# A change to a kernel

A Trainium2 kernel in raw Bass. Each change is traced through the code before it is run; then its result is given, and at the end why.

## The inputs

The reference program's inputs, by name, type and shape:

~~~text
x: float32 [4, 256, 256]
ctx_512: float32 [4, 256, 64]
g_xattn: float32 [2]
g_ffn: float32 [2]
L0_xattn_W_k: float32 [64, 64]
L0_xattn_b_k: float32 [64]
L0_xattn_ln_gamma: float32 [256]
L0_xattn_ln_beta: float32 [256]
L0_ffn_router_w: float32 [8, 256]
L0_ffn_gate_w: float32 [8, 688, 256]
L0_ffn_up_w: float32 [8, 688, 256]
L0_ffn_down_w: float32 [8, 256, 688]
L1_xattn_W: float32 [1, 128]
L1_xattn_b: float32 [1]
L1_ffn_gate_w: float32 [15, 256]
L1_ffn_w1: float32 [15, 176, 256]
L1_ffn_w2: float32 [15, 256, 176]
L1_ffn_w3: float32 [15, 176, 256]
L1_ffn_sw1: float32 [176, 256]
L1_ffn_sw2: float32 [256, 176]
L1_ffn_sw3: float32 [176, 256]
~~~

## The kernel

This version passes the check below. Parts that the changes do not touch are left out, as marked.

~~~python
import concourse.bass as bass
from concourse import mybir
from contextlib import ExitStack
P = 128
B, N, H, D = 4, 256, 256, 64
T = B * N
NT = T // P
KH = H // P
E0, F0 = 8, 688
E1, F1 = 15, 176
SHARED = 0
def most_tiles(experts):
    return min(experts * (T // P), (2 * T + (P - 1) * experts) // P)
S0, S1 = most_tiles(E0), most_tiles(E1)
KF0 = [(j, min(P, F0 - j * P)) for j in range(-(-F0 // P))]
KF1 = [(j, min(P, F1 - j * P)) for j in range(-(-F1 // P))]
CH0 = F0 // 2
GU0, GU1 = KH * 2 * F0, KH * 2 * F1
WD0, WD1 = len(KF0) * H, len(KF1) * H
GUALL = E0 * GU0
WDALL = E0 * WD0
def second_weights():
    had_gu = had_dn = 0
    for k in range(1, E0):
        gu, dn = min(E1 + 1, k * GU0 // GU1), min(E1 + 1, k * WD0 // WD1)
        if gu > had_gu or dn > had_dn:
# ... lines 27 to 39 stand in the diff
RING = 4
M_CTX = 0
M_WK = M_CTX + T
M_WJ = M_WK + D
M_WI = M_WJ + P
M_ALL = M_WI + 1
M_ROWS = 80
V_GAMMA, V_BETA, V_GX, V_GF = 0, N, 2 * N, 2 * N + 2
V_ALL = 2 * N + 4
LN_EPS = 1e-5
SIM_EPS = 1e-6
# ... lines 51 to 57 stand in the diff
    rows = nc.dram_tensor("rows", (T, H), fp32).ap()
    results = nc.dram_tensor("results", (2 * T + S1 * P, H), fp32).ap()
    rows_t = rows.rearrange("(i p) h -> p i h", p=P)
    results_t = results[0:2 * T, :].rearrange("(i p k) h -> p i (k h)", p=P, k=2)
    x_t = x.rearrange("(i p) h -> p i h", p=P)
    out_t = out.rearrange("(i p) h -> p i h", p=P)
    ctx = ExitStack()
    with ctx:
        def sb(name, shape, dt=fp32):
            return ctx.enter_context(nc.sbuf_tensor(name, shape, dt))
        def sem(name):
            return ctx.enter_context(nc.semaphore(name))
        wgu = sb("wgu", [P, GUALL])
        wdn = sb("wdn", [P, WDALL])
        xs = sb("xs", [P, NT, H])
        xn = sb("xn", [P, NT, H])
        edge = sb("edge", [P, NT, H])
        small_sb = sb("small_sb", [M_ROWS, M_ALL])
        vec_sb = sb("vec_sb", [P, V_ALL])
        router_sb = sb("router_sb", [P, KH, E0 + E1])
        cf = sb("cf", [P, C_ALL])
        ch = sb("ch", [P, H_ALL], fp16)
        gamma16 = sb("gamma16", [P, N])
        tg = sb("tg", [P, 4])
        edge_c = sb("edge_c", [P, 2])
        lower = sb("lower", [P, 2 * T])
        kvT = lower[0:D, 0:T]
        kv = sb("kv", [P, NT, D])
        half_si = sb("half_si", [P, NT])
        half_b = sb("half_b", [P, NT])
        pT = sb("pT", [P, 2, H])
        oT = lower[0:D, T:2 * T].rearrange("p (i n) -> p i n", n=P)
        z = sb("z", [P, 4, N])
        e = sb("e", [P, 2, N])
        st = sb("st", [P, NT, 6])
        mv = sb("mv", [P, NT, 2])
        ve = sb("ve", [P, NT])
        rs = sb("rs", [P, NT])
        mx = sb("mx", [P, NT])
        nmx = sb("nmx", [P, NT])
        sm = sb("sm", [P, NT])
        rc = sb("rc", [P, NT])
        cc = sb("cc", [P, NT])
        off = sb("off", [P, NT])
        x_in = sb("x_in", [P, RING, H])
        xT = sb("xT", [P, 2, H])
        th = sb("th", [P, F0])
        hh = sb("hh", [P, F0])
        hT = sb("hT", [P, len(KF0) * P])
# ... lines 107 to 115 stand in the diff
        xnT = wgu[:, free + 2 * NT * H:free + 3 * NT * H].rearrange("p (i h) -> p i h", h=H)
        psum = [ctx.enter_context(nc.psum_tensor(f"bank{i}", [P, 512], fp32)) for i in range(8)]
        ident = cf[:, C_ID:C_ID + P]
        x_here = [sem(f"x_here{i}") for i in range(B)]
        small_here, vec_here, router_here = sem("small_here"), sem("vec_here"), sem("router_here")
        const_here, constb_here = sem("const_here"), sem("constb_here")
        w0_here = [sem(f"w0_here{i}") for i in range(E0)]
        w1_here = [sem(f"w1_here{i}") for i, _ in enumerate(second_weights())]
        out_stored = sem("out_stored")
        kvT_done, kv_done, kvT_copied, kv_copied = sem("kvT_done"), sem("kv_done"), sem("kvT_copied"), sem("kv_copied")
        gates_done = sem("gates_done")
        p_var, p_rstd, p_ready = sem("p_var"), sem("p_rstd"), sem("p_ready")
        pT_done, pT_copied = sem("pT_done"), sem("pT_copied")
        oT_done, oT_copied, sim_done = sem("oT_done"), sem("oT_copied"), sem("sim_done")
        s_var, s_rstd, s_terms, s_read, z_scaled = (
            sem("s_var"), sem("s_rstd"), sem("s_terms"), sem("s_read"), sem("z_scaled"))
        gamma_ready, z_ready, exp_done = sem("gamma_ready"), sem("z_ready"), sem("exp_done")
        dve_step = sem("dve_step")
        first_scaled, first_added = sem("first_scaled"), sem("first_added")
        x2_var, x2_rstd = sem("x2_var"), sem("x2_rstd")
        mix_ready, mixed = sem("mix_ready"), sem("mixed")
        half_shared, gu_copied, z_copied, z_added = (
            sem("half_shared"), sem("gu_copied"), sem("z_copied"), sem("z_added"))
# ... lines 139 to 147 stand in the diff
                most = LARGEST.get(name, S1)
                if name == "scmp":
                    kept[name] = lower[:, 0:most]
                elif name in STAY:
                    kept[name] = sb("route_" + name, [P, most], dt)
                else:
                    flat = lower[:, filled[0]:filled[0] + most]
                    filled[0] += most
                    kept[name] = flat if dt == fp32 else flat.bitcast(dt)
            size = 1
            for x in shape:
                size *= x
            flat = kept[name][:, 0:size]
            if len(shape) == 1:
                return flat
            if len(shape) == 2:
                return flat.rearrange("p (a b) -> p a b", b=shape[1])
            return flat.rearrange("p (a b c) -> p a b c", b=shape[1], c=shape[2])
        class Mixture:
            def __init__(m, n, experts, tiles, kf, chunk, ahead):
                m.split = 4 if n == 0 else 1
                m.n, m.E, m.S, m.kf, m.ahead = n, experts, tiles, kf, ahead
# ... lines 170 to 176 stand in the diff
                m.logits_done, m.picked = sem(f"logits_done{n}"), sem(f"picked{n}")
                m.shifted, m.exps = sem(f"shifted{n}"), sem(f"exps{n}")
                m.ranks_done = sem(f"ranks_done{n}")
                m.onehots_ready, m.inverse_done = sem(f"onehots_ready{n}"), sem(f"inverse_done{n}")
                m.tokens_ready, m.targets_ready = sem(f"tokens_ready{n}"), sem(f"targets_ready{n}")
                m.experts_ready = sem(f"experts_ready{n}")
                m.rows_stored = sem(f"rows_stored{n}")
                m.x_loaded = [sem(f"x_loaded{n}{r}") for r in range(RING)]
                m.xT_done, m.xT_copied = sem(f"xT_done{n}"), sem(f"xT_copied{n}")
                m.gu_done, m.th_done, m.h_made = sem(f"gu_done{n}"), sem(f"th_done{n}"), sem(f"h_made{n}")
                m.hT_done = sem(f"hT_done{n}")
                m.hT_copied_a, m.hT_copied_v = sem(f"hT_copied_a{n}"), sem(f"hT_copied_v{n}")
                m.y_done, m.y_copied = sem(f"y_done{n}"), sem(f"y_copied{n}")
                m.y_stored = [sem(f"y_stored{n}{r}") for r in range(RING)]
                m.y_here = [sem(f"y_here{n}{b}") for b in range(B)]
                m.x_new = sem(f"x_new{n}")
# ... lines 193 to 207 stand in the diff
        def steps(eng, step, total, full):
            for s in range(RING):
                step(s, s)
            groups = full // RING
            with eng.Fori(1, groups) as j:
                for r in range(RING):
                    step(j * RING + r, r)
            for s in range(RING * groups, total):
                step(s, s % RING)
        def landed(n, r):
            return n * (16 // RING) + (16 - 16 // RING * r)
        def since(eng, semaphore, value):
            if not isinstance(value, int) or value > 0:
                eng.wait_ge(semaphore, value)
        def below(s, limit):
# ... lines 223 to 226 left out
        def _(sp):
            for b in range(B):
                sp.dma_start(xs[:, 2 * b:2 * b + 2, :], x_t[:, 2 * b:2 * b + 2, :]).then_inc(x_here[b], 16)
            sp.dma_start(router_sb[:], router).then_inc(router_here, 16)
            sp.dma_start(ch[:], const_h).then_inc(constb_here, 16)
# ... lines 232 to 236 left out
            for m in mix:
                for b in range(B):
                    sp.wait_ge(m.xn_ready, 2 * b + 2)
                    sp.dma_start(rows_t[:, 2 * b:2 * b + 2, :], xn[:, 2 * b:2 * b + 2, :]).then_inc(m.rows_stored, 16)
                if m is mix[0]:
                    for n, (k, gu_a, gu_z, dn_a, dn_z) in enumerate(second_weights()):
# ... lines 243 to 253 left out
                for r in range(RING):
                    last = (m.S - 1 - r) // RING * RING + r
                    sp.wait_ge(m.y_stored[r], landed(last, r))
                for b in range(B):
# ... lines 258 to 264 left out
        def _(pool):
            minus_half = cf[:, C_NH:C_NH + 1].to_broadcast([P, 2])
# ... lines 267 to 271 left out
            def scale_z(i):
                pool.wait_ge(s_read, i + 1)
                nc.gpsimd.tensor_tensor(z[:, i % 4, :], z[:, i % 4, :], gamma16[:], ALU.mult).then_inc(z_scaled, 1)
            for b in range(B):
# ... lines 276 to 278 left out
            for b in range(B):
# ... lines 280 to 283 left out
                if b + 1 < B:
                    rstd(b + 1, s_var, s_rstd)
            rstd(B - 1, mix[0].var, mix[0].rstd)
            def gather(m, t):
                nc.gpsimd.indirect_dma_start(
                    out=x_in[:, t % RING, :], out_offset=None, in_=rows,
                    in_offset=bass.IndirectOffsetOnAxis(ap=m.tok[:, t:t + 1], axis=0)).then_inc(m.x_loaded[t % RING], 16)
            def scatter(m, s):
                nc.gpsimd.indirect_dma_start(
                    out=results, out_offset=bass.IndirectOffsetOnAxis(ap=m.dst[:, s:s + 1], axis=0),
                    in_=y_sb[:, s % RING, :], in_offset=None).then_inc(m.y_stored[s % RING], 16)
            def ready_to_gather(m):
                pool.wait_ge(m.tokens_ready, 1)
                pool.wait_ge(m.rows_stored, 16 * B)
            def exchange(m, begun, extra):
# ... lines 299 to 303 left out
                for s in range(m.S):
                    if s + lead < m.S:
# ... lines 306 to 311 left out
            def finish_edge(s):
                if s < RING:
                    for i in range(2 * s, 2 * s + 2):
                        pool.wait_ge(edge_th, i + 1)
                        nc.gpsimd.tensor_scalar(edge[:, i, :], edge[:, i, :], edge_c[:, 0:1], edge_c[:, 0:1],
                                                ALU.mult, ALU.add).then_inc(edge_ready, 1)
            ready_to_gather(mix[0])
            exchange(mix[0], 0, finish_edge)
            def add_first(b):
                for i in (2 * b, 2 * b + 1):
                    pool.wait_ge(first_scaled, i - 1)
                    nc.gpsimd.tensor_tensor(xs[:, i, :], xs[:, i, :], y_got[:, i, 0, :], ALU.add).then_inc(first_added, 1)
# ... lines 324 to 328 left out
            for b in range(B):
                if b + 2 < B:
# ... lines 331 to 333 left out
            def hidden_shared(i):
                cols = slice(i % 2 * F1, (i % 2 + 1) * F1)
                pool.wait_ge(gu_copied, 2 * i + 2)
                since(pool, m1.hT_done, i - 1)
                nc.gpsimd.tensor_tensor(hh[:, cols], th[:, cols], gu_copy[:, i % 2, 0:F1],
                                        ALU.mult).then_inc(half_shared, 1)
                pool.wait_ge(half_shared, i + 1)
                nc.gpsimd.tensor_tensor(hh[:, cols], hh[:, cols], gu_copy[:, i % 2, F1:2 * F1],
                                        ALU.mult).then_inc(m1.h_made, 1)
            hidden_shared(0)
            hidden_shared(1)
            for i in range(NT):
# ... lines 346 to 348 left out
                nc.gpsimd.tensor_tensor(xs[:, i, :], edge[:, i, :], xs[:, i, :], ALU.add).then_inc(z_added, 1)
# ... lines 350 to 355 left out
        def _(act):
            act.dma_start(cf[:], const_f).then_inc(const_here, 16)
            act.dma_start(small_sb[:], small).then_inc(small_here, 16)
            act.dma_start(vec_sb[:], vecs.to_broadcast([P, V_ALL])).then_inc(vec_here, 16)
# ... lines 360 to 388 left out
            def copy_xnT(m, i, dst):
                act.wait_ge(m.xnT_done, i + 1)
                nc.scalar.activation(dst, psum[i % 2][:, 0:H], ACT.Copy).then_inc(m.xnT_copied, 1)
# ... lines 392 to 435 left out
            def route_exps(m):
                act.wait_ge(m.shifted, 1)
                nc.scalar.activation(m.ed, m.d, ACT.Exp).then_inc(m.exps, 1)
                if m.n == 1:
                    nc.scalar.activation(m.L2.rearrange("p i e -> p (i e)"),
                                         m.L2.rearrange("p i e -> p (i e)"), ACT.Exp).then_inc(m.exps, 1)
# ... lines 442 to 460 left out
            def step0(s, r):
                copy_hT(m, s, r)
                if below(s, m.S - 1):
# ... lines 464 to 468 left out
            steps(act, step0, m.S, m.S - 1)
# ... lines 470 to 491 left out
            for b in range(1, B):
                norm_rows(m1, b)
                copy_xnTs(b - 1)
            copy_xnTs(B - 1)
            def act_on_shared(i):
                tanh_half(m1, i, i % 2)
                nc.scalar.activation(gu_copy[:, i % 2, :], psum[i % 2][:, 0:2 * F1], ACT.Copy).then_inc(gu_copied, 1)
                cols = slice(i % 2 * F1, (i % 2 + 1) * F1)
                act.wait_ge(m1.th_done, i + 1)
                nc.scalar.activation(th[:, cols], th[:, cols], ACT.Identity,
                                     bias=cf[:, C_SLOT + 1:C_SLOT + 2]).then_inc(gu_copied, 1)
# ... lines 503 to 518 left out
            def step1(s, r):
                copy_hT(m1, s + NT, r)
                if below(s, m1.S - 2):
# ... lines 522 to 526 left out
            steps(act, step1, m1.S, m1.S - 2)
        @block.vector
        def _(dve):
            count = [0]
            def then(instruction):
                count[0] += 1
                instruction.then_inc(dve_step, 1)
                dve.wait_ge(dve_step, count[0])
            def did(instruction):
                count[0] += 1
                instruction.then_inc(dve_step, 1)
                return count[0]
            def after(n):
                dve.wait_ge(dve_step, n)
            def stats(src, b, eps, scale, signal):
                tiles = (2 * b, 2 * b + 1)
                ends = [did(nc.vector.bn_stats(st[:, i, :], src(i))) for i in tiles]
                for i, end in zip(tiles, ends):
                    after(end)
                    last = did(nc.vector.bn_aggr(mv[:, i, :], st[:, i, :]))
                after(last)
                nc.vector.tensor_scalar(ve[:, 2 * b:2 * b + 2], mv[:, 2 * b:2 * b + 2, 1], scale, eps,
                                        ALU.mult, ALU.add).then_inc(signal, 1)
            def rows_of_x(i):
                return xs[:, i, :]
            def x_norm(b, rstd, signal):
                dve.wait_ge(rstd, b + 1)
                for i in (2 * b, 2 * b + 1):
                    nc.vector.tensor_scalar(xn[:, i, :], xs[:, i, :], mv[:, i, 0:1], rs[:, i:i + 1],
                                            ALU.subtract, ALU.mult).then_inc(signal, 1)
            for b in range(B + 1):
                if b < B:
                    dve.wait_ge(x_here[b], 16)
                    stats(rows_of_x, b, LN_EPS, 1.0, p_var)
                if b >= 1:
                    x_norm(b - 1, p_rstd, p_ready)
            dve.wait_ge(vec_here, 16)
            dve.wait_ge(gates_done, 1)
            nc.vector.tensor_scalar(gamma16[:], vec_sb[:, V_GAMMA:V_GAMMA + N], SIM_SCALE, None,
# ... lines 566 to 572 stand in the diff
                dve.wait_ge(sim_done, 2 * b + 2)
                stats(score_bank, b, SIM_EPS, SIM_SCALE * SIM_SCALE, s_var)
            def norm_terms(b, rstd, signal):
                two = slice(2 * b, 2 * b + 2)
                dve.wait_ge(rstd, b + 1)
                nc.vector.scalar_tensor_tensor(out=off[:, two], in0=mv[:, two, 0], scalar=-1.0, in1=rs[:, two],
                                               op0=ALU.mult, op1=ALU.mult).then_inc(signal, 1)
            def score_shift(b):
                for i in (2 * b, 2 * b + 1):
                    dve.wait_ge(z_scaled, i + 1)
                    last = did(nc.vector.tensor_tensor_reduce(
                        out=z[:, i % 4, :], in0=z[:, i % 4, :], in1=vec_sb[:, V_BETA:V_BETA + N], scale=1.0,
                        scalar=NEVER, op0=ALU.add, op1=ALU.max, accum_out=mx[:, i:i + 1]))
                after(last)
                nc.vector.tensor_scalar(nmx[:, 2 * b:2 * b + 2], mx[:, 2 * b:2 * b + 2], -1.0, None,
                                        ALU.mult).then_inc(z_ready, 1)
            def attend(b):
                dve.wait_ge(exp_done, 2 * b + 2)
                then(nc.vector.reciprocal(rc[:, 2 * b:2 * b + 2], sm[:, 2 * b:2 * b + 2]))
                then(nc.vector.tensor_scalar(cc[:, 2 * b:2 * b + 2], rc[:, 2 * b:2 * b + 2], tg[:, 0:1], None,
                                             ALU.mult))
                for i in (2 * b, 2 * b + 1):
                    last = did(nc.vector.scalar_tensor_tensor(
                        out=xs[:, i, :], in0=e[:, i % 2, :], scalar=cc[:, i:i + 1], in1=xs[:, i, :],
                        op0=ALU.mult, op1=ALU.add))
                after(last)
                stats(rows_of_x, b, LN_EPS, 1.0, mix[0].var)
            score_stats(0)
            for b in range(B):
                norm_terms(b, s_rstd, s_terms)
                if b >= 1:
                    attend(b - 1)
                if b + 1 < B:
                    score_stats(b + 1)
                score_shift(b)
                if b >= 1:
                    norm_terms(b - 1, mix[0].rstd, mix[0].terms)
            attend(B - 1)
# ... lines 611 to 653 stand in the diff
                    out=m.R2, in0=m.base.unsqueeze(1).to_broadcast([P, NT, E]), scalar=float(P),
# ... lines 655 to 687 stand in the diff
                    then(nc.vector.tensor_scalar(m.den, m.ed, 1.0, None, ALU.add))
                else:
                    then(nc.vector.tensor_reduce(out=m.den, in_=m.L2, axis=X, op=ALU.add))
                then(nc.vector.reciprocal(m.p1, m.den))
                then(nc.vector.tensor_scalar(m.c1, m.p1, tg[:, 2 + m.n:3 + m.n], None, ALU.mult))
                then(nc.vector.tensor_tensor(m.c2, m.c1, m.ed, ALU.mult))
            route(mix[0])
            def copy_hT(m, s, r):
                dve.wait_ge(m.hT_done, s + 1)
                if m.n == 0:
                    nc.vector.tensor_scalar(hT[:, 512:640], psum[5][:, 0:P], 0.5, None, ALU.mult)
                    nc.vector.tensor_scalar(hT[0:KF0[-1][1], 640:768], psum[5][0:KF0[-1][1], P:2 * P], 0.5, None,
                                            ALU.mult).then_inc(m.hT_copied_v, 1)
                else:
                    nc.vector.tensor_scalar(hT[0:KF1[-1][1], P:2 * P], psum[5][0:KF1[-1][1], 0:P], 0.5, None,
                                            ALU.mult).then_inc(m.hT_copied_v, 1)
            def hidden(m, t, r, half_step, halves=(0, 1)):
                if m.n == 0:
                    for c in halves:
                        cols = slice(c * CH0, (c + 1) * CH0)
                        dve.wait_ge(m.th_done, 2 * t + c + 1)
                        nc.vector.scalar_tensor_tensor(out=hh[:, cols], in0=th[:, cols], scalar=1.0,
                                                       in1=psum[2 * c][:, 0:CH0], op0=ALU.add,
                                                       op1=ALU.mult).then_inc(half_step, 1)
                        dve.wait_ge(half_step, 2 * t + c + 1)
                        nc.vector.tensor_tensor(hh[:, cols], hh[:, cols], psum[2 * c + 1][:, 0:CH0],
                                                ALU.mult).then_inc(m.h_made, 1)
                else:
                    cols = slice(r * F1, (r + 1) * F1)
                    dve.wait_ge(m.th_done, t + 1)
                    since(dve, m.hT_done, t - 1)
                    nc.vector.scalar_tensor_tensor(out=hh[:, cols], in0=th[:, cols], scalar=1.0,
                                                   in1=psum[r][:, 0:F1], op0=ALU.add,
                                                   op1=ALU.mult).then_inc(half_step, 1)
                    dve.wait_ge(half_step, t + (1 - NT))
                    nc.vector.tensor_tensor(hh[:, cols], hh[:, cols], psum[r][:, F1:2 * F1],
                                            ALU.mult).then_inc(m.h_made, 1)
# ... lines 725 to 731 left out
            def step0(s, r):
                copy_hT(m, s, r)
                if below(s, m.S - 1):
                    hidden(m, s + 1, r, m.half, (0,))
                if below(s, m.S - 2):
                    copy_xT(m, s + 2, r % 2)
                if below(s, m.S - 1):
                    hidden(m, s + 1, r, m.half, (1,))
            steps(dve, step0, m.S, m.S - 2)
            def combine(m, b):
                dve.wait_ge(m.y_here[b], 16)
                ends = [did(nc.vector.scalar_tensor_tensor(
                    out=xs[:, i, :], in0=y_got[:, i, 0, :], scalar=m.c1[:, i:i + 1], in1=xs[:, i, :],
                    op0=ALU.mult, op1=ALU.add)) for i in (2 * b, 2 * b + 1)]
                for i, end in zip((2 * b, 2 * b + 1), ends):
                    after(end)
                    nc.vector.scalar_tensor_tensor(
                        out=xs[:, i, :], in0=y_got[:, i, 1, :], scalar=m.c2[:, i:i + 1], in1=xs[:, i, :],
                        op0=ALU.mult, op1=ALU.add).then_inc(m.x_new, 1)
            m1 = mix[1]
            def second(b):
                if b == 0:
                    combine(mix[0], b)
                else:
                    for i in (2 * b, 2 * b + 1):
                        dve.wait_ge(first_added, i - 1)
                        nc.vector.scalar_tensor_tensor(
                            out=xs[:, i, :], in0=y_got[:, i, 1, :], scalar=mix[0].c2[:, i:i + 1], in1=xs[:, i, :],
                            op0=ALU.mult, op1=ALU.add).then_inc(mix[0].x_new, 1)
                dve.wait_ge(mix[0].x_new, 2 * b + 2)
                stats(rows_of_x, b, LN_EPS, 1.0, x2_var)
            def mix_terms(b):
                two = slice(2 * b, 2 * b + 2)
                dve.wait_ge(x2_rstd, b + 1)
                then(nc.vector.tensor_scalar(rc[:, two], rs[:, two], edge_c[:, 1:2], None, ALU.mult))
                nc.vector.tensor_scalar(cc[:, two], rc[:, two], 1.0, None, ALU.add)
                nc.vector.scalar_tensor_tensor(out=nmx[:, two], in0=mv[:, two, 0], scalar=-1.0, in1=rc[:, two],
                                               op0=ALU.mult, op1=ALU.mult).then_inc(mix_ready, 1)
            def add_edge(b):
                for i in (2 * b, 2 * b + 1):
                    dve.wait_ge(mixed, i + 1)
                    last = did(nc.vector.tensor_tensor(xs[:, i, :], edge[:, i, :], xn[:, i, :], ALU.add))
                after(last)
# ... lines 775 to 779 left out
            for b in range(B):
                if b + 2 < B:
                    second(b + 2)
                if b + 1 < B:
# ... lines 784 to 787 left out
            norm_terms(B - 1, m1.rstd, m1.terms)
# ... lines 789 to 795 left out
            def step1(s, r):
                copy_hT(m1, s + NT, r)
                if below(s, m1.S - 3):
                    copy_xT(m1, s + 3, (r + 1) % 2)
                if below(s, m1.S - 2):
                    hidden(m1, s + (NT + 2), r % 2, m1.half)
            steps(dve, step1, m1.S, m1.S - 3)
            dve.wait_ge(z_added, NT)
            for b in range(B):
                combine(m1, b)
        @block.tensor
        def _(pe):
            mm = nc.tensor.matmul
            def turn(dst, src):
                return nc.tensor.transpose(dst, src, cf[:, C_ID:C_ID + P])
# ... lines 811 to 813 left out
            for i in range(NT):
                last = mm(psum[5][:, i * D:(i + 1) * D], ctx_all[:, i * P:(i + 1) * P], wk, start=True, stop=True)
            last.then_inc(kv_done, 1)
            pe.wait_ge(const_here, 16)
            def keys(h):
                mm(psum[3 + 3 * h][0:D, :], wk, ctx_all[:, h * 512:(h + 1) * 512], start=True,
                   stop=True).then_inc(kvT_done, 1)
            def turn_p(i):
                pe.wait_ge(p_ready, i + 1)
                since(pe, pT_copied, i - 1)
                for k in range(KH):
                    last = turn(psum[i % 2][:, k * P:(k + 1) * P], xn[:, i, k * P:(k + 1) * P])
                last.then_inc(pT_done, 1)
            def attend(i):
# ... lines 828 to 831 left out
                for k in range(KH):
                    last = mm(psum[2][0:D, 0:P], kv[:, 2 * (i // 2) + k, :], pT[:, i % 2, k * P:(k + 1) * P],
                              start=(k == 0), stop=(k == KH - 1))
                last.then_inc(oT_done, 1)
            def score(i):
                pe.wait_ge(kvT_copied, 1 + i // 4)
                pe.wait_ge(oT_copied, i + 1)
                since(pe, s_read, i - 3)
                b = i // 2
                mm(psum[SCORES[i % 4]][:, 0:N], oT[:, i, :], kvT[:, b * N:(b + 1) * N], start=True,
                   stop=True).then_inc(sim_done, 1)
            def turn_xn(m, i):
                pe.wait_ge(m.xn_ready, i + 1)
                since(pe, m.xnT_copied, i - 1)
                for k in range(KH):
                    last = turn(psum[i % 2][:, k * P:(k + 1) * P], xn[:, i, k * P:(k + 1) * P])
                last.then_inc(m.xnT_done, 1)
            def logits(m, i, src):
                pe.wait_ge(m.xnT_copied, i + 1)
                rw = router_sb[:, :, 0:E0] if m.n == 0 else router_sb[:, :, E0:E0 + E1]
                for k in range(KH):
                    last = mm(m.logits[i // (NT - 2)][:, i % (NT - 2), :], src[:, k * P:(k + 1) * P], rw[:, k, :],
                              start=(k == 0), stop=(k == KH - 1))
                last.then_inc(m.logits_done, 1)
            def ranks(m):
                pe.wait_ge(m.picked, 1)
                mm(m.ranks, ch[:, H_TRI:H_TRI + P], m.A, start=True, stop=False)
                for i in range(NT):
                    last = mm(m.ranks[:, i + 1:NT + 1, :], ch[:, H_ONE:H_ONE + P],
                              m.A[:, i:i + 1, :].to_broadcast([P, NT - i, m.E]), start=False, stop=(i == NT - 1))
                last.then_inc(m.ranks_done, 1)
# ... lines 863 to 869 stand in the diff
            keys(0)
            attend(0)
            turn_p(2)
            attend(1)
            score(0)
            turn_p(3)
            score(1)
            attend(2)
            keys(1)
            wj = small_sb[0:D + 1, M_WJ:M_WJ + P]
            wi = small_sb[0:D + 1, M_WI:M_WI + 1]
            def edges(h):
                mm(psum[6 - 5 * h][:, :], wj, ctx_all[:, h * 512:(h + 1) * 512], start=True,
                   stop=True).then_inc(sj_done, 1)
# ... lines 884 to 895 left out
            for i in range(NT):
                last = mm(psum[2][:, i:i + 1], ctx_all[:, i * P:(i + 1) * P], wi, start=True, stop=True)
            last.then_inc(si_done, 1)
# ... lines 899 to 905 left out
            for i in range(NT):
                if i + 1 < NT:
                    turn_xn(mix[0], i + 1)
                logits(mix[0], i, xT[:, i % 2, :])
            pe.wait_ge(constb_here, 16)
            ranks(mix[0])
            inverse(mix[0])
            def turn_x(m, t, r):
                pe.wait_ge(m.x_loaded[r], landed(t, r))
                since(pe, m.xT_copied, t)
                for k in range(KH):
                    last = turn(psum[6][:, k * P:(k + 1) * P], x_in[:, r, k * P:(k + 1) * P])
                last.then_inc(m.xT_done, 1)
            def turn_h(m, s, r):
                base = 0 if m.n == 0 else r * F1
                pe.wait_ge(m.h_made, (s + 1) * (2 if m.n == 0 else 1))
                for j, n in m.kf:
                    bank, col = (4, j * P) if j < m.split else (5, (j - m.split) * P)
                    last = nc.tensor.transpose(psum[bank][0:n, col:col + P],
                                               hh[:, base + j * P:base + j * P + n], cf[:, C_ID:C_ID + P])
                last.then_inc(m.hT_done, 1)
            def down(m, s, wd):
                pe.wait_ge(m.hT_copied_a, s + 1)
                pe.wait_ge(m.hT_copied_v, s + 1)
                for j, n in m.kf:
                    last = mm(psum[7][:, 0:H], hT[0:n, j * P:(j + 1) * P], wd(j, n),
                              start=(j == 0), stop=(j == len(m.kf) - 1))
                last.then_inc(m.y_done, 1)
            m = mix[0]
            def owner(m, t):
                return pe.value_load(m.owner[0:1, bass.ds(t, 1)], min_val=0, max_val=m.E - 1)
            def gate_up0(t, r):
                at = owner(m, t) * GU0
                pe.wait_ge(m.xT_copied, t + 1)
                for c in range(2):
                    for g in range(2):
                        for k in range(KH):
                            last = mm(psum[2 * c + g][:, 0:CH0], xT[:, r, k * P:(k + 1) * P],
                                      wgu[:, bass.ds(at + (k * 4 + 2 * c + g) * CH0, CH0)],
                                      start=(k == 0), stop=(k == KH - 1))
                    last.then_inc(m.gu_done, 1)
# ... lines 947 to 955 left out
            def step0(s, r):
# ... lines 957 to 960 left out
                if below(s, m.S - 1):
                    gate_up0(s + 1, (r + 1) % 2)
                if below(s, m.S - 2):
                    turn_x(m, s + 2, (r + 2) % RING)
                down0(s, r)
            steps(pe, step0, m.S, m.S - 2)
            m1 = mix[1]
            def gate_up1(r, src, at):
                for k in range(KH):
                    last = mm(psum[r][:, 0:2 * F1], src[:, k * P:(k + 1) * P],
                              wgu[:, bass.ds(at + k * 2 * F1, 2 * F1)], start=(k == 0), stop=(k == KH - 1))
                last.then_inc(m1.gu_done, 1)
# ... lines 973 to 978 left out
            for i in range(NT):
                if i + 1 < NT:
                    turn_xn(m1, i + 1)
                logits(m1, i, xnT[:, i, :])
            for n, (_, gu_a, gu_z, dn_a, dn_z) in enumerate(second_weights()):
# ... lines 984 to 986 left out
            ranks(m1)
            for i in range(NT):
                if i == NT // 2:
                    inverse(m1)
# ... lines 991 to 1002 left out
            def step1(s, r):
                turn_h(m1, s + NT, r % 2)
                if below(s, m1.S - 2):
                    gate_up_slots(s + 2, r % 2, owner(m1, s + 2))
                if below(s, m1.S - 3):
                    turn_x(m1, s + 3, (r + 3) % RING)
                if isinstance(s, int) and s == 0:
                    pe.wait_ge(z_copied, NT)
                at = owner(m1, s) * WD1 + WD1
                since(pe, m1.y_copied, s)
                down(m1, s + NT, lambda j, n: wdn[0:n, bass.ds(at + j * H, H)])
            steps(pe, step1, m1.S, m1.S - 3)
def _constants():
# ... lines 1016 to 1029 stand in the diff
    return c, half.astype(np.float16)
def kernel(**inputs):
    import numpy as np
    import concourse.bacc as bacc
    from concourse.bass_utils import run_bass_kernel_spmd
    a = {k: np.asarray(v) for k, v in inputs.items()}
    f32 = np.float32
    const_f, const_h = _constants()
    small = np.zeros((M_ROWS, M_ALL), f32)
    small[0:D, M_CTX:M_CTX + T] = a["ctx_512"].reshape(T, D).T
    small[D, M_CTX:M_CTX + T] = 1.0
    small[0:D, M_WK:M_WK + D] = a["L0_xattn_W_k"].T
    small[D, M_WK:M_WK + D] = a["L0_xattn_b_k"]
    small[0:D, M_WJ:M_WJ + P] = a["L1_xattn_W"][0, D:, None]
    small[D, M_WJ:M_WJ + P] = a["L1_xattn_b"][0]
    small[0:D, M_WI] = a["L1_xattn_W"][0, :D]
    vecs = np.concatenate([a["L0_xattn_ln_gamma"], a["L0_xattn_ln_beta"], a["g_xattn"], a["g_ffn"]])[None]
    router = np.concatenate([a["L0_ffn_router_w"], a["L1_ffn_gate_w"]], 0).T.reshape(KH, P, E0 + E1)
    def split(w, halves):
        e, f, _ = w.shape
        return w.reshape(e, halves, f // halves, KH, P).transpose(0, 4, 3, 1, 2)
    def shared_first(w, s):
        return np.concatenate([s[None], w], 0)
    gu0 = np.stack([split(a["L0_ffn_gate_w"], 2), split(a["L0_ffn_up_w"], 2)], 4)
    gu1 = np.stack([split(shared_first(a["L1_ffn_w1"], a["L1_ffn_sw1"]), 1),
# ... lines 1055 to 1058 left out
    arrays = {
        "x": a["x"].reshape(T, H), "small": small, "vecs": vecs, "router": router.transpose(1, 0, 2),
        "const_f": const_f, "const_h": const_h,
        "gu0": gu0.reshape(E0, P, GU0),
        "wd0a": d0[:, :cut].reshape(E0, cut // P, P, H).transpose(0, 2, 1, 3).reshape(E0, P, cut // P * H),
        "wd0b": d0[:, cut:],
        "gu1": gu1.reshape(E1 + 1, P, GU1), "wd1a": d1[:, :P], "wd1b": d1[:, P:],
    }
    arrays = {k: np.ascontiguousarray(v) for k, v in arrays.items()}
    nc = bacc.Bacc("TRN2", target_bir_lowering=False, num_devices=1)
    aps = [nc.dram_tensor(k, v.shape, mybir.dt.from_np(v.dtype), kind="ExternalInput").ap() for k, v in arrays.items()]
    out = nc.dram_tensor("out", (T, H), mybir.dt.float32, kind="ExternalOutput").ap()
    build(nc, *aps, out)
    r = run_bass_kernel_spmd(nc, [arrays], core_ids=[0])
    return r.results[0]["out"].reshape(B, N, H)
~~~

## The check

Each version is built for the chip and then run in the instruction-level simulator with its race detector on. The run must end, and the outputs must be finite and agree with the reference within bounds. A version can fail by a data race, a semaphore race, a deadlock, NaN or inf, wrong values, a read of memory that it has not written, or a refusal by the build. The simulator fills memory that was never written with NaN and refuses most reads of bytes that still belong to an earlier tile.

## Change 1, to the kernel above

~~~diff
--- before.py
+++ after.py
@@ -27,13 +27,11 @@
             yield k, had_gu, gu, had_dn, dn
         had_gu, had_dn = gu, dn
 C_ID = 0
-C_DESC = C_ID + P
-C_THR = C_DESC + 16
-C_LT = C_THR + NT
+C_LT = C_ID + P
 C_SLOT = C_LT + E1 * E1
 C_NH = C_SLOT + S1
 C_VAL = C_NH + 1
-C_PAD = C_VAL + 4 * NT
+C_PAD = C_VAL + 2 * NT
 C_ALL = C_PAD + S1
 H_TRI, H_ONE, H_LO, H_ALL = 0, P, 2 * P, 3 * P
 EARLY = 3
@@ -51,7 +49,7 @@
 SIM_SCALE = float(N) ** -0.5
 NEVER = -3.0e38
 def build(nc, x, small, vecs, router, const_f, const_h, gu0, wd0a, wd0b, gu1, wd1a, wd1b, out):
-    fp32, fp16, i32 = mybir.dt.float32, mybir.dt.float16, mybir.dt.int32
+    fp32, fp16, i32, u32 = mybir.dt.float32, mybir.dt.float16, mybir.dt.int32, mybir.dt.uint32
     ALU = mybir.AluOpType
     ACT = mybir.ActivationFunctionType
     X = mybir.AxisListType.X
@@ -107,9 +105,7 @@
         y_sb = sb("y_sb", [P, RING, H])
         lo1 = z[:].bitcast(fp16).rearrange("p a b -> p (a b)").rearrange("p (i n) -> p i n", n=P)
         hi1 = pT[:].bitcast(fp16).rearrange("p a b -> p (a b)")[:, 0:2 * NT * S1].rearrange("p (i s) -> p i s", s=S1)
-        hi2 = e[:].bitcast(fp16).rearrange("p a b -> p (a b)")[:, 0:4 * NT * S1].rearrange(
-            "p (i q s) -> p i q s", q=2, s=S1)
-        val16 = sb("val16", [P, 2 * NT, 2], fp16)
+        val32 = sb("val32", [P, 2 * NT], i32)
         gu_copy = y_sb[:].rearrange("p r h -> p (r h)")[:, 0:4 * F1].rearrange("p (r f) -> p r f", f=2 * F1)
         free = (E1 + 1) * GU1
         y_got = wgu[:, free:free + 2 * NT * H].rearrange("p (i k h) -> p i k h", k=2, h=H)
@@ -139,9 +135,9 @@
         sj_done, si_done, si_copied, edge_th, edge_c_ready, edge_ready = (
             sem("sj_done"), sem("si_done"), sem("si_copied"), sem("edge_th"), sem("edge_c_ready"), sem("edge_ready"))
         kept, filled = {}, [0]
-        LARGEST = {"oh": 2 * NT * E1, "w12": 2 * NT * E1, "A": (NT + 1) * E1, "cmp": E1 * NT,
-                   "lt": E1 * E1, "scmp": S1 * (E1 - 1), "place": 2 * NT, "lo": 2 * NT, "hi": 2 * NT, "lof": 2 * NT,
-                   "L2": NT * E1, "w": NT * E1, "R2": NT * E1}
+        LARGEST = {"oh": 2 * NT * E1, "w12": 2 * NT * E1, "A": (NT + 1) * E1,
+                   "lt": E1 * E1, "scmp": S1 * (E1 - 1), "place": 2 * NT, "lo": 2 * NT, "hi": 2 * NT,
+                   "L2": NT * E1, "R2": NT * E1, "top": NT * 8, "which": NT * 8}
         STAY = ("c1", "c2", "tok", "dst", "owner")
         def work(name, *shape, dt=fp32):
             if name not in kept:
@@ -170,7 +166,7 @@
                 m.logits = [psum[6][:, 0:(NT - 2) * experts].rearrange("p (i e) -> p i e", e=experts),
                             psum[2 + n][:, 0:2 * experts].rearrange("p (i e) -> p i e", e=experts)]
                 m.ranks = psum[0 if n == 0 else 2][:, 0:(NT + 1) * experts].rearrange("p (i e) -> p i e", e=experts)
-                m.inverse = psum[3][:, 0:2 * tiles].rearrange("p (q s) -> p q s", q=2)
+                m.inverse = psum[3][:, 0:tiles]
                 m.terms = sem(f"terms{n}")
                 m.var, m.rstd, m.xn_ready = sem(f"var{n}"), sem(f"rstd{n}"), sem(f"xn_ready{n}")
                 m.xnT_done, m.xnT_copied = sem(f"xnT_done{n}"), sem(f"xnT_copied{n}")
@@ -193,15 +189,17 @@
                 m.half = sem(f"half{n}")
                 W, k2 = experts, 2 * NT
                 m.oh, m.w12 = work("oh", 2, NT, W), work("w12", 2, NT, W)
-                m.L2, m.w, m.R2 = (work(x, NT, W) for x in ("L2", "w", "R2"))
+                m.L2, m.R2 = (work(x, NT, W) for x in ("L2", "R2"))
+                m.top, m.which = work("top", NT, 8), work("which", NT, 8, dt=u32)
+                m.v1, m.v2 = m.top[:, :, 0], m.top[:, :, 1]
                 m.A = work("A", NT + 1, W, dt=fp16)
                 m.place, m.lo, m.hi = (work(x, k2, dt=i32) for x in ("place", "lo", "hi"))
-                m.lof = work("lof", k2)
                 m.tok, m.dst, m.pad = work("tok", tiles, dt=i32), work("dst", tiles, dt=i32), work("pad", tiles)
-                m.v1, m.v2, m.m, m.d, m.ed = (work(x, NT) for x in ("v1", "v2", "m", "d", "ed"))
+                m.d, m.ed = work("d", NT), work("ed", NT)
                 m.den, m.p1, m.c1, m.c2 = (work(x, NT) for x in ("den", "p1", "c1", "c2"))
-                m.cmp, m.lt = work("cmp", W, NT), work("lt", W, W)
-                m.tl, m.base, m.incl = work("tl", W), work("base", W), work("incl", W)
+                m.lt = work("lt", W, W)
+                m.filled, m.tl = work("filled", W, dt=i32), work("tl", W, dt=i32)
+                m.base, m.incl = work("base", W), work("incl", W)
                 m.scmp, m.ownf = work("scmp", tiles, W - 1), work("ownf", tiles)
                 m.owner = work("owner", tiles, dt=i32)
         mix = [Mixture(0, E0, S0, KF0, CH0, 1), Mixture(1, E1, S1, KF1, F1, 2)]
@@ -566,7 +564,7 @@
                                     ALU.mult).then_inc(gamma_ready, 1)
             nc.vector.tensor_scalar(edge_c[:, 0:1], tg[:, 1:2], 0.3, None, ALU.mult).then_inc(edge_c_ready, 1)
             nc.vector.tensor_scalar(edge_c[:, 1:2], tg[:, 1:2], 0.4, None, ALU.mult)
-            nc.vector.tensor_copy(val16[:].rearrange("p i q -> p (i q)"), cf[:, C_VAL:C_VAL + 4 * NT])
+            nc.vector.tensor_copy(val32[:], cf[:, C_VAL:C_VAL + 2 * NT])
             def score_bank(i):
                 return psum[SCORES[i % 4]][:, 0:N]
             def score_stats(b):
@@ -611,43 +609,31 @@
             norm_terms(B - 1, mix[0].rstd, mix[0].terms)
             def route(m):
                 E = m.E
-                desc = cf[:, C_DESC:C_DESC + E]
                 lt = cf[:, C_LT:C_LT + E1 * E1].rearrange("p (a b) -> p a b", a=E1)[:, 0:E, 0:E]
+                slots = cf[:, C_SLOT:C_SLOT + S1]
                 def wide(v):
                     return v.unsqueeze(2).to_broadcast([P, v.shape[1], E])
-                def first_best(i, logits, best, onehot):
-                    then(nc.vector.tensor_reduce(out=best, in_=logits, axis=X, op=ALU.max))
-                    if i.stop - i.start == 2:
-                        for n, j in enumerate(range(i.start, i.stop)):
-                            last = did(nc.vector.scalar_tensor_tensor(
-                                out=m.w[:, j], in0=logits[:, n], scalar=best[:, n:n + 1], in1=desc,
-                                op0=ALU.is_equal, op1=ALU.mult))
-                        after(last)
-                    else:
-                        then(nc.vector.tensor_tensor(m.w[:, i], logits, wide(best), ALU.is_equal))
-                        then(nc.vector.tensor_tensor(m.w[:, i], m.w[:, i], desc.unsqueeze(1).to_broadcast(
-                            [P, i.stop - i.start, E]), ALU.mult))
-                    then(nc.vector.tensor_reduce(out=m.m[:, i], in_=m.w[:, i], axis=X, op=ALU.max))
-                    then(nc.vector.tensor_tensor(onehot, m.w[:, i], wide(m.m[:, i]), ALU.is_equal))
+                def logits(i):
+                    return m.logits[i // (NT - 2)][:, i % (NT - 2), :]
                 nc.vector.memset(m.A[:, NT, :], 0.0)
-                parts = (slice(0, NT - 2), slice(NT - 2, NT))
-                for i, logits in zip(parts, m.logits):
-                    dve.wait_ge(m.logits_done, i.stop)
-                    first_best(i, logits, m.v1[:, i], m.oh[:, 0, i])
-                    then(nc.vector.scalar_tensor_tensor(out=m.L2[:, i], in0=m.oh[:, 0, i], scalar=NEVER,
-                                                        in1=logits, op0=ALU.mult, op1=ALU.add))
-                    first_best(i, m.L2[:, i], m.v2[:, i], m.oh[:, 1, i])
-                    last = nc.vector.tensor_tensor(m.A[:, i, :], m.oh[:, 0, i], m.oh[:, 1, i], ALU.add)
-                last.then_inc(m.picked, 1)
+                for i in range(NT):
+                    dve.wait_ge(m.logits_done, i + 1)
+                    then(nc.vector.max(m.top[:, i, :], logits(i)))
+                    last = did(nc.vector.max_index(m.which[:, i, :], m.top[:, i, :], logits(i)))
+                after(last)
+                for k in range(2):
+                    last = did(nc.vector.tensor_tensor(
+                        m.oh[:, k], slots[:, 0:E].unsqueeze(1).to_broadcast([P, NT, E]),
+                        wide(m.which[:, :, k]), ALU.is_equal))
+                after(last)
+                nc.vector.tensor_tensor(m.A[:, 0:NT, :], m.oh[:, 0], m.oh[:, 1], ALU.add).then_inc(m.picked, 1)
                 if m.n == 1:
-                    for i, logits in zip(parts, m.logits):
-                        nc.vector.tensor_tensor(m.L2[:, i], logits, wide(m.v1[:, i]), ALU.subtract)
+                    for i, source in zip((slice(0, NT - 2), slice(NT - 2, NT)), m.logits):
+                        nc.vector.tensor_tensor(m.L2[:, i], source, wide(m.v1[:, i]), ALU.subtract)
                 nc.vector.tensor_tensor(m.d, m.v2, m.v1, ALU.subtract).then_inc(m.shifted, 1)
                 dve.wait_ge(m.ranks_done, 1)
-                then(nc.vector.tensor_tensor(
-                    m.cmp, m.ranks[:, NT, :].unsqueeze(2).to_broadcast([P, E, NT]),
-                    cf[:, C_THR:C_THR + NT].unsqueeze(1).to_broadcast([P, E, NT]), ALU.is_gt))
-                then(nc.vector.tensor_reduce(out=m.tl, in_=m.cmp, axis=X, op=ALU.add))
+                then(nc.vector.tensor_scalar(m.filled, m.ranks[:, NT, :], float(P - 1), None, ALU.add))
+                then(nc.vector.tensor_scalar(m.tl, m.filled, 7, None, ALU.logical_shift_right))
                 then(nc.vector.tensor_tensor(m.lt, lt, m.tl.unsqueeze(1).to_broadcast([P, E, E]), ALU.mult))
                 then(nc.vector.tensor_reduce(out=m.base, in_=m.lt, axis=X, op=ALU.add))
                 then(nc.vector.scalar_tensor_tensor(
@@ -655,33 +641,29 @@
                     in1=m.ranks[:, 0:NT, :], op0=ALU.mult, op1=ALU.add))
                 then(nc.vector.tensor_tensor(m.w12, m.oh,
                                              m.R2.unsqueeze(1).to_broadcast([P, 2, NT, E]), ALU.mult))
-                then(nc.vector.tensor_reduce(out=m.lof, in_=m.w12.rearrange("p k i e -> p (k i) e"),
-                                             axis=X, op=ALU.add))
-                then(nc.vector.tensor_copy(m.place, m.lof))
+                with nc.allow_low_precision("the places are whole numbers below 4096"):
+                    then(nc.vector.tensor_reduce(out=m.place, in_=m.w12.rearrange("p k i e -> p (k i) e"),
+                                                 axis=X, op=ALU.add))
+                then(nc.vector.tensor_scalar(m.hi, m.place, 7, None, ALU.logical_shift_right))
                 nc.vector.tensor_scalar(m.lo, m.place, P - 1, None, ALU.bitwise_and)
-                then(nc.vector.tensor_scalar(m.hi, m.place, 7, None, ALU.logical_shift_right))
-                nc.vector.tensor_copy(m.lof, m.lo)
                 then(nc.vector.tensor_tensor(
-                    hi1[:, :, 0:m.S], cf[:, C_SLOT:C_SLOT + m.S].unsqueeze(1).to_broadcast([P, 2 * NT, m.S]),
+                    hi1[:, :, 0:m.S], slots[:, 0:m.S].unsqueeze(1).to_broadcast([P, 2 * NT, m.S]),
                     m.hi.unsqueeze(2).to_broadcast([P, 2 * NT, m.S]), ALU.is_equal))
-                for q in range(2):
-                    nc.vector.tensor_tensor(
-                        hi2[:, :, q, 0:m.S], hi1[:, :, 0:m.S],
-                        val16[:, :, q:q + 1].to_broadcast([P, 2 * NT, m.S]), ALU.mult)
                 for i in range(2 * NT):
-                    nc.vector.tensor_scalar(lo1[:, i, :], ch[:, H_LO:H_LO + P], m.lof[:, i:i + 1], None,
-                                            ALU.is_equal).then_inc(m.onehots_ready, 1)
+                    nc.vector.tensor_scalar(lo1[:, i, :], ch[:, H_LO:H_LO + P], m.lo[:, i:i + 1], val32[:, i:i + 1],
+                                            ALU.is_equal, ALU.mult).then_inc(m.onehots_ready, 1)
                 dve.wait_ge(m.inverse_done, 1)
-                nc.vector.tensor_copy(m.tok, m.inverse[:, 0, :]).then_inc(m.tokens_ready, 1)
+                then(nc.vector.tensor_scalar(m.dst, m.inverse, -1.0, 0.0, ALU.add, ALU.max))
+                nc.vector.tensor_scalar(m.tok, m.dst, 1, None, ALU.logical_shift_right).then_inc(m.tokens_ready, 1)
                 then(nc.vector.tensor_tensor(m.incl, m.base, m.tl, ALU.add))
                 then(nc.vector.tensor_tensor(
                     m.scmp[0:1], cf[0:1, C_SLOT:C_SLOT + m.S].unsqueeze(2).to_broadcast([1, m.S, E - 1]),
                     m.incl[0:1, 0:E - 1].unsqueeze(1).to_broadcast([1, m.S, E - 1]), ALU.is_ge))
                 then(nc.vector.tensor_reduce(out=m.ownf[0:1, :], in_=m.scmp[0:1], axis=X, op=ALU.add))
                 nc.vector.tensor_copy(m.owner[0:1, :], m.ownf[0:1, :]).then_inc(m.experts_ready, 1)
-                then(nc.vector.scalar_tensor_tensor(out=m.pad, in0=m.inverse[:, 1, :], scalar=0.0,
+                then(nc.vector.scalar_tensor_tensor(out=m.pad, in0=m.inverse, scalar=0.0,
                                                     in1=cf[:, C_PAD:C_PAD + m.S], op0=ALU.is_equal, op1=ALU.mult))
-                nc.vector.scalar_tensor_tensor(out=m.dst, in0=m.inverse[:, 1, :], scalar=-1.0, in1=m.pad,
+                nc.vector.scalar_tensor_tensor(out=m.dst, in0=m.inverse, scalar=-1.0, in1=m.pad,
                                                op0=ALU.add, op1=ALU.add).then_inc(m.targets_ready, 1)
                 dve.wait_ge(m.exps, m.n + 1)
                 if m.n == 0:
@@ -863,7 +845,7 @@
             def inverse(m):
                 for i in range(2 * NT):
                     pe.wait_ge(m.onehots_ready, i + 1)
-                    last = mm(m.inverse, lo1[:, i, :], hi2[:, i, :, 0:m.S], start=(i == 0), stop=(i == 2 * NT - 1))
+                    last = mm(m.inverse, lo1[:, i, :], hi1[:, i, 0:m.S], start=(i == 0), stop=(i == 2 * NT - 1))
                 last.then_inc(m.inverse_done, 1)
             turn_p(0)
             turn_p(1)
@@ -1016,14 +998,11 @@
     import numpy as np
     c = np.zeros((P, C_ALL), np.float32)
     c[:, C_ID:C_ID + P] = np.eye(P)
-    c[:, C_DESC:C_DESC + 16] = 16 - np.arange(16)
-    c[:, C_THR:C_THR + NT] = [-1] + [P * i for i in range(1, NT)]
     c[:, C_LT:C_LT + E1 * E1] = np.tril(np.ones((E1, E1)), -1).ravel()
     c[:, C_SLOT:C_SLOT + S1] = np.arange(S1)
     c[:, C_NH] = -0.5
-    token = P * np.arange(NT)[None, :, None] + np.arange(P)[:, None, None]
-    token, pick = np.broadcast_arrays(token[:, None], np.arange(2)[None, :, None, None])
-    c[:, C_VAL:C_VAL + 4 * NT] = np.concatenate([token, 2 * token + pick + 1], 3).reshape(P, 4 * NT)
+    token = P * np.arange(NT)[None, :] + np.arange(P)[:, None]
+    c[:, C_VAL:C_VAL + 2 * NT] = np.concatenate([2 * token + 1, 2 * token + 2], 1)
     c[:, C_PAD:C_PAD + S1] = 2 * T + 1 + P * np.arange(S1)[None] + np.arange(P)[:, None]
     half = np.concatenate([np.triu(np.ones((P, P)), 1), np.ones((P, P)),
                            np.broadcast_to(np.arange(P), (P, P))], 1)
~~~

### Trace

1. The diff in order.
- Constants: C_DESC and C_THR go. C_LT is at C_ID+P. C_VAL is 2*NT wide.
- `u32` is added.
- `hi2` and `val16` go. `val32` [P,16] int32 comes.
- LARGEST loses cmp, lof and w, and gains top and which.
- `m.inverse` becomes psum[3][:, 0:tiles].
- Work tiles: top, which (uint32) and filled (int32) are added, tl becomes int32, and v1/v2 become views of top.
- DVE fills val32 from cf.
- `route`: selection is now max/max_index per tile, waiting on logits_done i+1. Tile counts come from add and shift, place is int32, the one-hots carry the values, and tok is derived from dst.
- PE `inverse` reads hi1 instead of hi2.
- `_constants` matches the new columns.

2. Sizes. NT = 8, S0 = min(64, 3064//128) = 23, S1 = min(120, 3953//128) = 30. hi1 needs 16*30 = 480 fp16 of the 1024 in pT. lo1 needs 16*128 = 2048 fp16, exactly z. Both fit.

3. `lower` holds 2048 words. oh+w12 480, L2+R2 240, top+which 128, A 135, place/lo/hi 48, pad 30, d/ed/den/p1 120, lt 225, filled/tl/base/incl 120, ownf 30: 1556. The overlay scmp takes words 0 to 419, inside oh and w12, which are both last read before scmp is written. Space is fine. Early writes over kvT/oT: DVE has passed exp_done 8 in `attend(B - 1)`, so the scores that read them are finished.

4. Do the new columns match? place is flattened "(k i)", so index k*8+i. C_VAL is concat of 2*token+1 (k=0) and 2*token+2 (k=1), with token = 128*i+p. Largest value is 2*1023+2 = 2048, exact in fp16. The product with a 0/1 hi1 sums one term per place, so inverse = 2*token+pick+1, or 0 when empty. dst = max(inverse-1, 0), and tok = dst>>1 = token; an empty place gives 0, a valid row. Values hold.

5. Tile counts. Old thresholds [-1,128,...] gave at least one tile; now (count+127)>>7 gives 0 for count 0, 1 for 128, 2 for 129. Does an empty expert break the owner? incl is cumulative and owner counts incl[e] <= s, so an empty expert is skipped; unused slots go to E-1. The total stays within S. Correct.

6. Operands. `lo1[:, i, :]` is made with two pointer scalars, m.lo and val32, both int32. The Trainium skill's page on DVE scalar operands lets a [P,1] scalar be int32 provided both share a dtype, which they do; the values are below 2^24. Shifts run on int32 in and out. The int32 reduction sits in `allow_low_precision`. max reads 8 or 15 values and writes 8; max_index writes uint32. The compare of which against slots gives 0/1 in fp32. No operand is unlawful by what is printed.

7. DVE ordering. hi is finished by `then` before hi1 reads it. lo has no increment of its own, but the following hi1 carries `then`, and DVE is a strict FIFO, so lo is complete before lo1. The max of tile i ends by `then` before max_index i reads top. After the loop `after(last)` covers all of which. The second `after(last)` covers oh before A. A signals picked, which `ranks` waits on. dst is read by tok, and the next `then` steps finish before dst is rewritten. PE's read of hi1 follows onehots_ready, incremented after hi1's wait. m1's rewrite of hi1 follows mix[0]'s inverse_done. Each is ordered.

8. PSUM in the selection loop. The old code did `dve.wait_ge(m.logits_done, i.stop)`, that is 6 for the first part and 8 for the second. The banks are `m.logits = [psum[6] ..., psum[2 + n] ...]`: tiles 0..5 in bank 6, tiles 6 and 7 in bank 2 (n=0) or 3 (n=1). While DVE worked on bank 6, PE could write only the other bank.

9. New loop, first trip: i=0, wait logits_done >= 1, then `nc.vector.max(m.top[:, 0, :], logits(0))` reads bank 6, columns 0:8. What is PE allowed to do then? Its loop is turn_xn(i+1) then `logits(mix[0], i, ...)`. After logits(0) increments, it turns tile 2 into bank 0 and issues logits(1), whose only wait is `pe.wait_ge(m.xnT_copied, i + 1)`, an ACT signal. logits(1) writes bank 6, columns 8:16, all 128 partitions.

10. Does anything chain DVE's read to that write? The turns wait on xn_ready and xnT_copied. xn rows depend on the terms DVE issued before `route`, not on max or max_index. PE first waits on `m.picked` in `ranks`, after all eight tiles. So no edge exists between DVE's reads of tile 0 and PE's writes of tiles 1..5.

11. Middle trip i=3: DVE reads columns 24:32 of bank 6 on logits_done 4; logits(4) and logits(5) still may write bank 6. Trip i=5: logits_done 6 means bank 6 is finished, and PE is writing bank 2; but i=6 on logits_done 7 meets logits(7) in that bank. For m1 the pattern repeats in banks 6 and 3.

12. Disjoint columns do not help: the Trainium skill's PSUM page says a TensorE write and a VectorE read in one bank and quadrant at once raise PSUM_COLLISION even at disjoint columns, and that guarding is by bank × quadrant, not by address.

13. Remaining PSUM uses: inverse shares bank 3 with m1's second logits. m1's L2 reads bank 3 before the one-hots are made, and PE writes it only after onehots_ready 1, so that is ordered. ranks in bank 0 or 2 is read after ranks_done. These hold.

14. Weighing: arithmetic, space, operands and DVE waits hold. The finer wait on logits_done leaves DVE reads and PE writes of bank 6 unordered from the first tile of mix[0]. That comes before any later route step. The forecast is a PSUM bank conflict reported by the race detector; the residual doubt is whether the overlap is flagged when columns differ.

Verdict before the run: it fails with a data race (chance of passing: 20 in 100).

### Result

The version failed with a data race.

~~~text
PsumBankConflict: PSUM bank conflict (core 0): DVE READ(bank6) and the earlier PE WRITE(bank6) both use PSUM bank 6, partitions 0-31, and nothing orders them: the earlier instruction is PE instruction #82 and engine DVE is only synchronized with PE instructions through #66.
Prior Instruction I-2331 :  PE Matmult out=[dt.float32@bank6_set+32:[[512, 128], [1, 8]]] in=[dt.float32@router_sb_set+23:[[46, 128], [1, 8]], dt.float32@xT_set+128:[[512, 128], [1, 128]]] start_tensor_calc=False stop_tensor_calc=True tile_size=(128, 128) tile_position=(0, 0)  update:S[logits_done0]++1
Current Instruction I-1469 : DVE Max wait:S[logits_done0]>=1 out=[dt.float32@lower_set+720:[[2048, 128], [1, 8]]] in=[dt.float32@bank6_set:[[512, 128], [1, 8]]]  update:S[dve_step]++1
~~~

## Trying a fix

Steps 9, 10 and 12 found it: `nc.vector.max` on bank6 columns 0:8 waits `logits_done0` >= 1, PE #66, while Matmult #82 writes columns 8:16. The wait must cover every write to the bank: NT - 2 for tiles 0 to 5, NT for both last tiles.

~~~diff
--- before.py
+++ after.py
@@ -618,5 +618,5 @@
                 nc.vector.memset(m.A[:, NT, :], 0.0)
                 for i in range(NT):
-                    dve.wait_ge(m.logits_done, i + 1)
+                    dve.wait_ge(m.logits_done, NT - 2 if i < NT - 2 else NT)
                     then(nc.vector.max(m.top[:, i, :], logits(i)))
                     last = did(nc.vector.max_index(m.which[:, i, :], m.top[:, i, :], logits(i)))
~~~

Six increments end every logits write to bank 6, and eight end those to bank 2 or 3, so each Max and MaxIndex reads a bank that PE has finished; `picked` still holds back `ranks`. PE needs nothing from this loop for its eight tiles, so no deadlock arises. The remaining doubt is a fault hidden behind the first one: the int32 pointer scalars of `lo1`, the mixed dtypes, or a left-out line that needs a tile for every expert. Chance of passing: 80 in 100.

The patched version passed the check.

The run confirms the coarser wait: the check passes and reported no second fault behind the first; the patched version was not run on a chip. The patch cures the fault and gives up only the early start on tiles 0 to 4 and on tile 6. The cause's "Matmult #82 writes columns 8:16" is false: `bank6_set+32` is columns 32:40, tile 4.

## Why change 1 failed

Before the change, `dve.wait_ge(m.logits_done, i.stop)` waited for 6 and then 8, so each bank was finished before its first read. The rule comes from the message and from the Trainium skill's PSUM page: a TensorE write and a VectorE read of one bank and quadrant that nothing orders conflict even at disjoint columns.

The page reports error 1004 and wrong data on trn2, so a run on a chip would be expected to report that error and could read wrong logits when the two accesses overlap (not run).

The trace in hindsight. The trace's forecast and its cause were right; steps 9 to 12 decided it. Step 8 is false in "PE could write only the other bank": `turn_xn(m, 7)` could also write `psum[1]` after the sixth logits. The conclusion for bank 6 is unaffected.

Recounted, the 1556 words hold, and the message's lower_set+720 agrees with `top` following 480 + 240 words.

The doubt in step 14, whether differing columns are flagged, is settled: columns 0 to 7 against 32 to 39 are. The named write, tile 4, is among the tiles 1 to 5 of step 10. Step 11's later meeting, `i=6` against `logits(7)`, was not reached; the patched version removes it by waiting for 8 before it reads tile 6.

To carry over. When a wait on a PE count is split from a group to single tiles, list which tiles share a PSUM bank and check that, at the smaller count, PE may not still write that bank in a 32-partition quadrant that the reader uses, whatever the columns, unless something else orders the two.
